# Running maximum of the attention scores: source of the rows and the release of their PSUM banks

A Trainium2 kernel in raw Bass, reviewed for correctness before it was run.

## The reference

~~~python
import numpy as np
import jax
import jax.numpy as jnp
def _softmax(x, axis=-1):
    return jax.nn.softmax(x, axis=axis)
def _gelu(x):
    return jax.nn.gelu(x, approximate=True)
def _silu(x):
    return jax.nn.silu(x)
def _sigmoid(x):
    return jax.nn.sigmoid(x)
def _layernorm(x, axis=-1, eps=1e-05):
    m = jnp.mean(x, axis=axis, keepdims=True)
    v = jnp.var(x, axis=axis, keepdims=True)
    return (x - m) / jnp.sqrt(v + eps)
def _scatter_add(tgt, idx, src, axis=0):
    return tgt.at[idx].add(src)
def _segment_sum(src, seg, n):
    return jax.ops.segment_sum(src, seg, n)
kernel_name = 'mk_seq_postln_d1_jaxref_r8_02b1c3'
def setup_inputs(seed: int=0):
    np.random.seed(seed)
    _w = jnp.asarray
    def _L0_attn_setup():
        import jax, jax.numpy as jnp
        import numpy as np
        B, S, D = (1, 256, 512)
        H = 32
        QL = 192
        KVL = 64
        DN = 128
        DR = 64
        DV = 128
        BASE = 10000.0
        FACTOR = 40.0
        BFAST, BSLOW = (32.0, 1.0)
        OLD_CTX = 4096.0
        MSCALE = 1.0
        def _yarn_inv_freq():
            freqs = 1.0 / BASE ** (jnp.arange(0, DR, 2, dtype=jnp.float32) / DR)
            wavelengths = 2.0 * jnp.pi / freqs
            ramp = jnp.clip((wavelengths / OLD_CTX - BSLOW) / (BFAST - BSLOW), 0.0, 1.0)
            scale = 1.0 - ramp + ramp * FACTOR
            return (freqs / scale, MSCALE)
        def _apply_rope(x, inv_freq, mscale):
            seq = x.shape[-2]
            pos = jnp.arange(seq, dtype=jnp.float32)
            f = jnp.concatenate([pos[:, None] * inv_freq[None, :]] * 2, axis=-1)
            cos = jnp.cos(f) * mscale
            sin = jnp.sin(f) * mscale
            half = DR // 2
            x1, x2 = (x[..., :half], x[..., half:])
            c1, c2 = (cos[:, :half], cos[:, half:])
            s2 = sin[:, half:]
            return jnp.concatenate([x1 * c1 - x2 * s2, x1 * s2 + x2 * c2], axis=-1)
        key = jax.random.key(seed)
        ks = jax.random.split(key, 10)
        def glorot(k, shape):
            lim = np.sqrt(6.0 / (shape[0] + shape[1])).astype(np.float32)
            return jax.random.uniform(k, shape, jnp.float32, -lim, lim)
        return {'hidden_states': jax.random.normal(ks[0], (B, S, D), jnp.float32), 'w_q_down': glorot(ks[1], (D, QL)), 'w_q_up_nope': glorot(ks[2], (QL, H * DN)), 'w_q_up_rope': glorot(ks[3], (QL, H * DR)), 'w_kv_down': glorot(ks[4], (D, KVL)), 'w_k_rope': glorot(ks[5], (D, DR)), 'w_uk': glorot(ks[6], (H * DN, KVL)), 'w_uv': glorot(ks[7], (H * DV, KVL)), 'w_out': glorot(ks[8], (H * DV, D))}
    _L0_attn_in = _L0_attn_setup()
    def _L0_ffn_setup():
        import jax, jax.numpy as jnp
        import numpy as np
        R = 16
        NUM_EXPERTS = 8
        TOP_K = 2
        LORA_ALPHA = 32
        SCALING = LORA_ALPHA / R
        key = jax.random.key(seed)
        ks = jax.random.split(key, 6)
        d_in, d_out = (512, 512)
        x = jax.random.normal(ks[0], (4, 256, d_in), dtype=jnp.float32)
        W_base = jax.random.normal(ks[1], (d_out, d_in), dtype=jnp.float32) * 0.02
        b_base = jax.random.normal(ks[2], (d_out,), dtype=jnp.float32) * 0.02
        W_router = jax.random.normal(ks[3], (NUM_EXPERTS, d_in), dtype=jnp.float32) * 0.01
        A = jax.random.normal(ks[4], (NUM_EXPERTS, R, d_in), dtype=jnp.float32) * 0.02
        B = jax.random.normal(ks[5], (NUM_EXPERTS, d_out, R), dtype=jnp.float32) * 0.02
        return {'x': x, 'W_base': W_base, 'b_base': b_base, 'W_router': W_router, 'A': A, 'B': B}
    _L0_ffn_in = _L0_ffn_setup()
    _d = {'L0_attn_hidden_states': _L0_attn_in['hidden_states'], 'L0_attn_w_q_down': _L0_attn_in['w_q_down'], 'L0_attn_w_q_up_nope': _L0_attn_in['w_q_up_nope'], 'L0_attn_w_q_up_rope': _L0_attn_in['w_q_up_rope'], 'L0_attn_w_kv_down': _L0_attn_in['w_kv_down'], 'L0_attn_w_k_rope': _L0_attn_in['w_k_rope'], 'L0_attn_w_uk': _L0_attn_in['w_uk'], 'L0_attn_w_uv': _L0_attn_in['w_uv'], 'L0_attn_w_out': _L0_attn_in['w_out'], 'L0_ffn_W_base': _L0_ffn_in['W_base'], 'L0_ffn_b_base': _L0_ffn_in['b_base'], 'L0_ffn_W_router': _L0_ffn_in['W_router'], 'L0_ffn_A': _L0_ffn_in['A'], 'L0_ffn_B': _L0_ffn_in['B']}
    _x0 = _d['L0_attn_hidden_states']
    _d['L0_attn_hidden_states'] = jax.random.normal(jax.random.fold_in(jax.random.key(seed), 1), (1, 1024, 512), dtype=_x0.dtype)
    del _x0
    return _d
def reference(L0_attn_hidden_states, L0_attn_w_q_down, L0_attn_w_q_up_nope, L0_attn_w_q_up_rope, L0_attn_w_kv_down, L0_attn_w_k_rope, L0_attn_w_uk, L0_attn_w_uv, L0_attn_w_out, L0_ffn_W_base, L0_ffn_b_base, L0_ffn_W_router, L0_ffn_A, L0_ffn_B):
    def _L0_attn_ref(hidden_states, w_q_down, w_q_up_nope, w_q_up_rope, w_kv_down, w_k_rope, w_uk, w_uv, w_out):
        import jax, jax.numpy as jnp
        import numpy as np
        B, S, D = (1, 256, 512)
        H = 32
        QL = 192
        KVL = 64
        DN = 128
        DR = 64
        DV = 128
        BASE = 10000.0
        FACTOR = 40.0
        BFAST, BSLOW = (32.0, 1.0)
        OLD_CTX = 4096.0
        MSCALE = 1.0
        def _yarn_inv_freq():
            freqs = 1.0 / BASE ** (jnp.arange(0, DR, 2, dtype=jnp.float32) / DR)
            wavelengths = 2.0 * jnp.pi / freqs
            ramp = jnp.clip((wavelengths / OLD_CTX - BSLOW) / (BFAST - BSLOW), 0.0, 1.0)
            scale = 1.0 - ramp + ramp * FACTOR
            return (freqs / scale, MSCALE)
        def _apply_rope(x, inv_freq, mscale):
            seq = x.shape[-2]
            pos = jnp.arange(seq, dtype=jnp.float32)
            f = jnp.concatenate([pos[:, None] * inv_freq[None, :]] * 2, axis=-1)
            cos = jnp.cos(f) * mscale
            sin = jnp.sin(f) * mscale
            half = DR // 2
            x1, x2 = (x[..., :half], x[..., half:])
            c1, c2 = (cos[:, :half], cos[:, half:])
            s2 = sin[:, half:]
            return jnp.concatenate([x1 * c1 - x2 * s2, x1 * s2 + x2 * c2], axis=-1)
        b, s, _ = hidden_states.shape
        c_q = hidden_states @ w_q_down
        q_nope = (c_q @ w_q_up_nope).reshape(b, s, H, DN).transpose(0, 2, 1, 3)
        q_rope = (c_q @ w_q_up_rope).reshape(b, s, H, DR).transpose(0, 2, 1, 3)
        c_kv = hidden_states @ w_kv_down
        k_rope = (hidden_states @ w_k_rope)[:, None]
        inv_freq, mscale = _yarn_inv_freq()
        q_rope = _apply_rope(q_rope, inv_freq, mscale)
        k_rope = _apply_rope(k_rope, inv_freq, mscale)
        wuk = w_uk.reshape(H, DN, KVL)
        q_lat = jnp.einsum('bhsd,hdr->bhsr', q_nope, wuk)
        scores = jnp.einsum('bhsr,btr->bhst', q_lat, c_kv) + jnp.einsum('bhsd,btd->bhst', q_rope, k_rope[:, 0])
        scores = scores / jnp.sqrt(jnp.float32(DN + DR))
        causal = jnp.tril(jnp.ones((s, s), dtype=bool))
        scores = jnp.where(causal, scores, jnp.finfo(scores.dtype).min)
        probs = jax.nn.softmax(scores, axis=-1)
        out_lat = jnp.einsum('bhst,btr->bhsr', probs, c_kv)
        wuv = w_uv.reshape(H, DV, KVL)
        out = jnp.einsum('bhsr,hdr->bhsd', out_lat, wuv)
        out = out.transpose(0, 2, 1, 3).reshape(b, s, H * DV)
        return out @ w_out
    def _L0_ffn_ref(x, W_base, b_base, W_router, A, B):
        import jax, jax.numpy as jnp
        import numpy as np
        R = 16
        NUM_EXPERTS = 8
        TOP_K = 2
        LORA_ALPHA = 32
        SCALING = LORA_ALPHA / R
        orig_shape = x.shape
        d_in = x.shape[-1]
        x_flat = x.reshape(-1, d_in)
        logits = x_flat @ W_router.T
        probs = jax.nn.softmax(logits, axis=-1)
        topk_probs, topk_idx = jax.lax.top_k(probs, TOP_K)
        topk_probs = topk_probs / jnp.sum(topk_probs, axis=-1, keepdims=True)
        onehot = jax.nn.one_hot(topk_idx, NUM_EXPERTS, dtype=x.dtype)
        combine = jnp.einsum('nk,nke->ne', topk_probs, onehot)
        h = jnp.einsum('nd,erd->ner', x_flat, A)
        hw = h * combine[:, :, None]
        expert_out = jnp.einsum('ner,eor->no', hw, B) * SCALING
        base_out = x_flat @ W_base.T + b_base
        out = base_out + expert_out
        return out.reshape(*orig_shape[:-1], W_base.shape[0])
    x = L0_attn_hidden_states
    x = _layernorm(x + _L0_attn_ref(x, L0_attn_w_q_down, L0_attn_w_q_up_nope, L0_attn_w_q_up_rope, L0_attn_w_kv_down, L0_attn_w_k_rope, L0_attn_w_uk, L0_attn_w_uv, L0_attn_w_out), axis=-1)
    x = _layernorm(x + _L0_ffn_ref(x, L0_ffn_W_base, L0_ffn_b_base, L0_ffn_W_router, L0_ffn_A, L0_ffn_B), axis=-1)
    return x
_drawn_inputs = setup_inputs
def setup_inputs(seed=0):
    import zlib
    import numpy as np
    out = dict(_drawn_inputs(seed))
    spreads = {}
    factors = {'L0_attn_w_q_down': 5.36,
     'L0_attn_w_q_up_nope': 8.0,
     'L0_attn_w_q_up_rope': 5.65,
     'L0_attn_w_k_rope': 5.573,
     'L0_attn_w_uk': 8.0,
     'L0_ffn_b_base': 3.244}
    for name, (base, spread) in spreads.items():
        noise = np.random.default_rng([zlib.crc32(name.encode()), seed]).standard_normal(out[name].shape)
        drawn = base * np.exp(spread * noise) if base else spread * noise
        out[name] = jnp.asarray(drawn.astype(out[name].dtype))
    for name, factor in factors.items():
        out[name] = (out[name] * factor).astype(out[name].dtype)
    return out
~~~

## The kernel before

This version passed the check below.

Parts that the change does not touch are left out, as marked.

~~~python
from contextlib import ExitStack
import concourse.bass as bass
from concourse import mybir
F32 = mybir.dt.float32
F32R = mybir.dt.float32r
BF16 = mybir.dt.bfloat16
ALU = mybir.AluOpType
ACT = mybir.ActivationFunctionType
AX_X = mybir.AxisListType.X
P = 128
S = 1024
D = 512
H = 32
QL = 192
R = 64
DN = 128
PAIRS = H // 2
T = S // P
KD = D // P
BANK = 512
NE, RANK = 8, 16
LORA_SCALE = 32 / RANK
EPS = 1e-5
SCALE = float(1.0 / (DN + R) ** 0.5)
ROW_W = [S - P * j for j in range(T)]
ROW_AT = [sum(ROW_W[:j]) for j in range(T)]
HEAD_COLS = sum(ROW_W)
CHUNKS = [(0,), (1, 2), (3, 4), (5, 6, 7)]
EARLY_ROWS = 5
EXP_B = {(0, 1): 0, (0, 4): 1, (1, 2): 2, (1, 6): 3}
CHUNK_OF = [c for j in range(T) for c in range(len(CHUNKS)) if j in CHUNKS[c]]
Z_AT, A_AT, B_AT, ST_W = 0, 128, 256, 384
LB_AFTER = 0
UNF = 16
BANKS = 6
PRE = [f"cq{part}_{c}" for part in (1, 2) for c in range(2)] + [f"k{n}_{c}" for c in range(2) for n in "zab"] \
    + ["v_0", "v_1", "m"] + [f"f{n}_{c}" for c in range(2) for n in "zab"]
def step_uses(g):
    s, f, p, o = g < PAIRS, g + 1 < PAIRS, 1 <= g <= PAIRS, g >= 2
    uses = []
    if s:
        uses += [f"row{h}{j}" for h in range(2) for j in range(T)]
    if f:
        uses += ["m"]
# ... lines 45 to 59 left out
def reader(name):
    if name.startswith("row"):
        return "row"
    return "act" if name[:2] in ("ka", "kb", "fa", "fb") or name[0] == "v" else "dve"
STEPS = PAIRS + 2
STEADY = 2
LOOP = (STEADY + 1, PAIRS - 3)
def plan():
    written, reads = {"row": 0, "job": 0}, {"row": 0, "act": 0, "dve": 0}
    holds = [None] * BANKS
    table = {}
    for g in [None, *range(STEPS)]:
        bank = 0
        for name in PRE if g is None else step_uses(g):
            wide = name.startswith("row") and ROW_W[int(name[-1])] > BANK
            if wide and bank % 2:
                bank += 1
            banks = [bank % BANKS] + [bank % BANKS + 1] * wide
            bank += 1 + wide
            who = reader(name)
            kind = "row" if who == "row" else "job"
            written[kind] += 1
            reads[who] += 1
            before = sorted({holds[b] for b in banks if holds[b]}, key=str)
            table[g, name] = (banks, written[kind], reads[who], before)
            for b in banks:
                holds[b] = (who, g, name)
    return table, dict(reads)
PLAN, ALL_READS = plan()
GROWTH = {who: sum(reader(u) == who for u in step_uses(STEADY)) for who in ("row", "act", "dve")}
GROWTH["job"] = GROWTH["act"] + GROWTH["dve"]
class Use:
    def __init__(self, g, name, back=0):
        fixed = g is None or isinstance(g, int)
        at = g if g is None else g - back if fixed else STEADY
        extra = None if fixed else g - (STEADY + back)
        self.banks, done, read, self.before = PLAN[at, name]
        self.bank = self.banks[0]
        self.who = reader(name)
        self.step, self.at = g, at
        kind = "row" if self.who == "row" else "job"
        self.done = done if fixed else extra * GROWTH[kind] + done
        self.read = read if fixed else extra * GROWTH[self.who] + read
    def frees(self):
        for who, g, name in self.before if self.step is None or isinstance(self.step, int) else \
                PLAN[STEADY + 1, self.name_of()][3]:
            if self.step is None or isinstance(self.step, int):
                yield who, Use(g, name).read
            else:
                yield who, Use(self.step, name, back=STEADY + 1 - g).read
    def name_of(self):
        return next(n for (g, n), v in PLAN.items() if g == self.at and v[0] is self.banks)
def build(nc, xT, xres, wq_down, wk, qw, ow, tables, ident, ident16, mask16, rank_tab, ffn_w, bias, out):
    with ExitStack() as ctx:
        def sb(name, shape, dt=F32):
            return ctx.enter_context(nc.sbuf_tensor(name, shape, dt))
        def ps(name, shape, dt=F32):
            return ctx.enter_context(nc.psum_tensor(name, shape, dt))
        def sem(name):
            return ctx.enter_context(nc.semaphore(name))
# ... lines 120 to 123 left out
        q_lo = sb("q_lo", [P, 2, S], F32R)
        turned = sb("turned", [P, BANK])
        fused = sb("fused", [P, 2, BANK])
        cos_sin = sb("cos_sin", [P, 2, S])
        c1_hi = sb("c1_hi", [P, S], F32R)
# ... lines 129 to 151 left out
        inv_col = sb("inv_col", [P, 2, T])
        bank_ps = ps("bank_ps", [P, BANKS, BANK])
        att_ps = ps("att_ps", [P, 2, BANK])
        max_dram = nc.dram_tensor("max_rows", (2, S), F32, kind="Internal").ap()
        inv_dram = nc.dram_tensor("inv_rows", (2, S), F32, kind="Internal").ap()
        def row(slot, j):
            return ring[:, slot, ROW_AT[j]:ROW_AT[j] + ROW_W[j]]
        flat = ring[:, :, :].rearrange("p a n -> p (a n)")
        at = [0]
# ... lines 161 to 168 left out
        HW = NE * RANK + NE
# ... lines 170 to 201 left out
        ld_id = sem("ld_id")
        ld_y = sem("ld_y")
        ld_qw = sem("ld_qw")
        ld_ow = sem("ld_ow")
        ld_ffn = sem("ld_ffn")
        max_written = sem("max_written")
        max_loaded = [sem("max_loaded_a"), sem("max_loaded_b")]
        inv_written = sem("inv_written")
        inv_loaded = sem("inv_loaded")
        job_done = sem("job_done")
        dve_read = sem("dve_read")
        act_read = sem("act_read")
        row_done = sem("row_done")
        row_copied = sem("row_copied")
        row_maxed = sem("row_maxed")
        centred = sem("centred")
        exped = sem("exped")
        summed = sem("summed")
        inv_ready = sem("inv_ready")
        att_done = sem("att_done")
        att_scaled = sem("att_scaled")
        att_hi_set = sem("att_hi_set")
        att_lo_set = sem("att_lo_set")
        n_hi_set = sem("n_hi_set")
        c_hi_set = sem("c_hi_set")
        rot_set = sem("rot_set")
        fused_set = sem("fused_set")
        qk_hi_set = sem("qk_hi_set")
        qk_lo_set = sem("qk_lo_set")
        st_rot_hi = sem("st_rot_hi")
        st_rot_lo = sem("st_rot_lo")
        st_lat_hi = sem("st_lat_hi")
        st_lat_lo = sem("st_lat_lo")
        y_set = sem("y_set")
        mean_linked = sem("mean_linked")
        spread_ready = sem("spread_ready")
        x1_set = sem("x1_set")
        x1_turned = sem("x1_turned")
        x1T_set = sem("x1T_set")
        hr_done = sem("hr_done")
        hr_set = sem("hr_set")
        logits_centred = sem("logits_centred")
        logits_exped = sem("logits_exped")
        hw_set = sem("hw_set")
        hw_turned = sem("hw_turned")
        hT_set = sem("hT_set")
        ff_done = sem("ff_done")
        x1b_set = sem("x1b_set")
        var_ready = sem("var_ready")
        sd_ready = sem("sd_ready")
        res_set = sem("res_set")
        out_written = sem("out_written")
        read_by = {"row": row_copied, "act": act_read, "dve": dve_read}
        def run_steps(eng, step):
            for g in range(LOOP[0]):
                step(g, g % 2)
            with eng.Fori(LOOP[0], LOOP[1], 2) as g:
                step(g, LOOP[0] % 2)
                step(g + 1, 1 - LOOP[0] % 2)
            for g in range(LOOP[1], STEPS):
                step(g, g % 2)
        def ffn_banks(rows, jobs):
            return [att_ps[:, 0, :], att_ps[:, 1, :], *jobs, *rows]
        def parts(g):
            if not isinstance(g, int):
                return True, True, True, True
            return g < PAIRS, g + 1 < PAIRS, 1 <= g <= PAIRS, g >= 2
        block = ctx.enter_context(nc.Block())
        @block.sync
        def _(sp):
            sp.dma_start(wqd_sb, wq_down).then_inc(ld_cq, 16)
            for k in range(KD):
                sp.dma_start(xT_sb[:, k, :], xT[:, k, :]).then_inc(ld_cq, 16)
            sp.dma_start(wk_sb, wk).then_inc(ld_k, 16)
            sp.dma_start(cos_sin[:, :, :], tables).then_inc(ld_tab, 16)
            sp.dma_start(qw_sb[:, :], qw[0, :, :]).then_inc(ld_qw, 16)
            sp.dma_start(id32[:, :], ident).then_inc(ld_id, 16)
            sp.dma_start(id16[:, :], ident16).then_inc(ld_id, 16)
            sp.dma_start(causal16[:, :], mask16).then_inc(ld_id, 16)
            sp.dma_start(ow_sb[:, :], ow[0, :, :]).then_inc(ld_ow, 16)
            sp.dma_start(y[:, :, :], xres.rearrange("(i p) d -> p i d", p=P)).then_inc(ld_y, 16)
            def values_of(*targets):
                return [t if isinstance(t, int) else sp.to_reg(t) for t in targets]
            def maxima(g, h):
                reduced, written, used = values_of(Use(g, f"t{'ab'[h]}_1").read,
                                                   (2 * g + h + 1) * UNF, (2 * g + h - 1) * T)
                sp.wait_ge(dve_read, reduced)
                sp.dma_start(max_dram[h, :].rearrange("(p i) -> p i", i=T), max_col[:, h, :]).then_inc(max_written, 16)
                sp.wait_ge(max_written, written)
                if not isinstance(g, int) or g > 0:
                    sp.wait_ge(centred, used)
                sp.dma_start(maxes[:, h, :], max_dram[h:h + 1, :].partition_broadcast(P).rearrange("p a s -> p (a s)")
                             ).then_inc(max_loaded[h], 16)
            def step(g, par):
                scores, queries, vals, _ = parts(g)
                if queries:
                    sp.wait_ge(st_lat_lo, g + 1)
                    sp.wait_ge(st_rot_hi, 2 * g + 2)
                    sp.wait_ge(st_rot_lo, 2 * g + 2)
                    src = qw[g + 1, :, :] if isinstance(g, int) else qw[bass.ds(g + 1, 1), :, :].rearrange("a p n -> p (a n)")
                    sp.dma_start(qw_sb[:, :], src).then_inc(ld_qw, 16)
                if scores:
                    maxima(g, 0)
                    maxima(g, 1)
                if vals:
                    ready0, ready1, written, split, n_made = values_of(2 * g - 1, 2 * g, g * (2 * UNF), g - 1, g)
                    sp.wait_ge(inv_ready, ready0)
                    sp.dma_start(inv_dram[0, :].rearrange("(p i) -> p i", i=T), inv_col[:, 0, :]).then_inc(inv_written, 16)
                    sp.wait_ge(inv_ready, ready1)
                    sp.dma_start(inv_dram[1, :].rearrange("(p i) -> p i", i=T), inv_col[:, 1, :]).then_inc(inv_written, 16)
                    if not isinstance(g, int) or g > 1:
                        sp.wait_ge(att_lo_set, split)
                    sp.wait_ge(inv_written, written)
                    for h in range(2):
                        sp.dma_start(att[R * h:R * h + R, :],
                                     inv_dram[h:h + 1, :].partition_broadcast(R).rearrange("p a s -> p (a s)")
                                     ).then_inc(inv_loaded, 16)
                    if scores:
                        sp.wait_ge(n_hi_set, g)
                        src = ow[g, :, :] if isinstance(g, int) else ow[bass.ds(g, 1), :, :].rearrange("a p n -> p (a n)")
                        sp.dma_start(ow_sb[:, :], src).then_inc(ld_ow, 16)
                if isinstance(g, int) and g == PAIRS:
                    sp.wait_ge(att_done, PAIRS - 1)
                    sp.wait_ge(summed, 2 * T * (PAIRS - 1))
                    n = KD * D + KD * HW + D
                    sp.dma_start(flat[:, 0:n], ffn_w).then_inc(ld_ffn, 16)
                    sp.dma_start(bias_sb, bias.partition_broadcast(P).rearrange("p a s -> p (a s)")).then_inc(ld_ffn, 16)
                    sp.dma_start(flat[:, n + D:n + D + T * NE], rank_tab).then_inc(ld_ffn, 16)
            run_steps(sp, step)
            for i in range(T):
                sp.wait_ge(res_set, i + 1)
                sp.dma_start(out[i * P:(i + 1) * P, :], res[:, i, :]).then_inc(out_written, 16)
            sp.wait_ge(out_written, 16 * T)
        @block.tensor
        def _(pe):
            def open_use(g, name):
                use = Use(g, name)
                for who, count in use.frees():
                    pe.wait_ge(read_by[who], count)
                return use
            def open_job(g, name):
                return bank_ps[:, open_use(g, name).bank, :]
            def queries(g, step_g, chunks):
                if 0 in chunks:
                    pe.wait_ge(st_rot_hi, 2 * g + 2)
                    pe.wait_ge(st_rot_lo, 2 * g + 2)
                    pe.wait_ge(st_lat_hi, 2 * g + 2)
                    pe.wait_ge(st_lat_lo, g + 1)
                    pe.wait_ge(dve_read, Use(step_g, "m").read)
                for c in chunks:
                    s0, s1 = c * BANK, (c + 1) * BANK
                    for name, col in (("z", Z_AT), ("a", A_AT), ("b", B_AT)):
                        o = open_job(step_g, f"f{name}_{c}")
                        w = slice(col, col + P)
                        passes = [(st1_hi[:, w], c1_hi[:, s0:s1]), (st1_hi[:, w], c1_lo[:, s0:s1]),
                                  (st1_lo[:, w], c1_hi[:, s0:s1]), (st2[:, w], c2_hh[:, s0:s1]),
                                  (st2[0:R, w], c2_lo[:, s0:s1])]
                        for n, (a, b) in enumerate(passes):
                            mm = pe.matmul(o, a, b, start=(n == 0), stop=(n == len(passes) - 1))
                        mm.then_inc(job_done, 1)
            def fuse_q(g, step_g):
                pe.wait_ge(ld_qw, UNF * (g + 1))
                o = open_job(step_g, "m")
                for n in range(4):
                    half, h = n // 2, n % 2
                    mm = pe.matmul(o[:, n * R:(n + 1) * R], qnT[h][:, half * P:(half + 1) * P], wuk[h],
                                   start=(n == 0), stop=(n == 3), skip_group_check=True)
                mm.then_inc(job_done, 1)
            def score_row(g, h, j):
                bank = open_use(g, f"row{h}{j}").bank
                chunks = 2 if ROW_W[j] > BANK else 1
                w = ROW_W[j] // chunks
                for c in range(chunks):
                    o = bank_ps[:, bank + c, 0:w]
                    q0 = P * j + c * w
                    kk = slice(P * j, P * j + P)
                    pe.matmul(o, key_hi[:, h, kk], q_hi[:, h, q0:q0 + w], start=True, stop=False)
                    pe.matmul(o, key_hi[:, h, kk], q_lo[:, h, q0:q0 + w], start=False, stop=False)
                    if c == 0:
                        pe.matmul(o[:, 0:P], id16[:, :], causal16[:, :], start=False, stop=False)
                    mm = pe.matmul(o, key_lo[:, h, kk], q_hi[:, h, q0:q0 + w], start=False, stop=True)
                mm.then_inc(row_done, 1)
            def turn(g, kind, h, src):
                v = src.rearrange("p (q i) -> p i q", i=T)
                for c in range(2):
                    o = open_job(g, f"{kind}{'ab'[h]}_{c}")
                    for i in range(4):
                        mm = pe.transpose(o[:, P * i:P * i + P], v[:, 4 * c + i, :], id32[:, :])
                    mm.then_inc(job_done, 1)
            def step(g, par):
                scores, queries_, vals, output = parts(g)
# ... lines 393 to 410 left out
                if output:
                    pe.wait_ge(att_hi_set, g - 1)
                    pe.wait_ge(att_lo_set, g - 1)
                    pe.wait_ge(n_hi_set, g - 1)
                    pe.wait_ge(dve_read, Use(g, "n", back=1).read)
                    outputs(0, 4)
                if scores:
                    pe.wait_ge(row_maxed, (2 * g + 1) * T)
                    turn(g, "t", 0, top[:, 0, :])
                    pe.wait_ge(row_maxed, (2 * g + 2) * T)
                    turn(g, "t", 1, top[:, 1, :])
                if queries_:
# ... lines 423 to 427 left out
                if vals:
# ... lines 429 to 433 left out
                    if output:
                        pe.wait_ge(att_scaled, g - 1)
                    slot = 2 * (1 - par)
                    for j in range(T):
                        if j == LB_AFTER:
# ... lines 439 to 441 left out
                        for c in range(2):
                            s0, s1 = max(c * BANK, P * j), (c + 1) * BANK
                            if s0 >= s1:
                                continue
                            for h in range(2):
                                mm = pe.matmul(att_ps[R * h:R * h + R, c, s0 - c * BANK:], values[:, j, :],
                                               row(slot + h, j)[:, s0 - P * j:s1 - P * j],
                                               start=(j == 0), stop=(j == 4 * c + 3))
                    mm.then_inc(att_done, 1)
            pe.wait_ge(ld_cq, 5 * UNF)
            for part in range(2):
                for c in range(2):
                    o = open_job(None, f"cq{part + 1}_{c}")
                    for k in range(KD):
                        mm = pe.matmul(o, wqd_sb[:, k, part * P:(part + 1) * P], xT_sb[:, k, c * BANK:(c + 1) * BANK],
                                       start=(k == 0), stop=(k == KD - 1))
                    mm.then_inc(job_done, 1)
            pe.wait_ge(ld_k, UNF)
            for c in range(2):
                for n, name in enumerate("zab"):
                    o = open_job(None, f"k{name}_{c}")
                    for k in range(KD):
                        mm = pe.matmul(o, wk_sb[:, k, n * P:(n + 1) * P], xT_sb[:, k, c * BANK:(c + 1) * BANK],
                                       start=(k == 0), stop=(k == KD - 1))
                    mm.then_inc(job_done, 1)
# ... lines 467 to 475 left out
            pe.wait_ge(c_hi_set, 4)
            pe.wait_ge(dve_read, Use(None, "cq2_1").read)
            queries(0, None, (0, 1))
            pe.wait_ge(ld_id, 3 * UNF)
            pe.wait_ge(act_read, Use(None, "v_1").read)
            run_steps(pe, step)
            rows = [bank_ps[:, n, :] for n in range(4)]
            jobs = [bank_ps[:, n, :] for n in (4, 5)]
            pe.wait_ge(dve_read, ALL_READS["dve"])
            for i in range(T):
                pe.wait_ge(x1_set, i + 1)
# ... lines 487 to 523 left out
        def _(act):
            def job(g, name):
                use = Use(g, name)
                act.wait_ge(job_done, use.done)
                return bank_ps[:, use.bank, :]
            def rotary_weights(g):
                act.wait_ge(ld_qw, UNF * (g + 1))
# ... lines 531 to 538 left out
            def queries(n, step_g, kind, hi):
                for c in range(2):
                    for h in range(2):
# ... lines 542 to 545 left out
                        act.wait_ge(rot_set, 4 * n + 2 * c + h + 1)
                        act.activation(fused[lat, h, :], o[lat, :], ACT.Copy).then_inc(act_read, 1)
                    for h in range(2):
                        act.wait_ge(fused_set, 4 * n + 2 * c + h + 1)
                        act.wait_ge(act_read, Use(step_g, f"{kind}{'ab'[h]}_{c}").read)
                        act.activation(hi[:, h, c * BANK:(c + 1) * BANK], fused[:, h, :], ACT.Copy
                                       ).then_inc(qk_hi_set, 1)
            def exp_chunk(head, slot, c):
                js = CHUNKS[c]
                act.wait_ge(centred, head * T + js[-1] + 1)
                part = ring[:, slot, ROW_AT[js[0]]:ROW_AT[js[-1]] + ROW_W[js[-1]]]
                act.activation(part, part, ACT.Exp, scale=SCALE).then_inc(exped, 1)
            def copy_row(g, h, j, slot):
                use = Use(g, f"row{h}{j}")
                act.wait_ge(row_done, use.done)
                w = ROW_W[j]
                if w > BANK:
                    src = bank_ps[:, use.bank:use.bank + 2, 0:w // 2]
                    dst = row(slot, j).rearrange("p (c w) -> p c w", c=2)
                else:
                    src, dst = bank_ps[:, use.bank, 0:w], row(slot, j)
                act.activation(dst, src, ACT.Copy).then_inc(row_copied, 1)
            def step(g, par):
                scores, queries_, vals, output = parts(g)
# ... lines 570 to 592 left out
            for part, hi in enumerate((c1_hi, c2_hh)):
                for c in range(2):
                    o = job(None, f"cq{part + 1}_{c}")
                    act.activation(hi[:, c * BANK:(c + 1) * BANK], o, ACT.Copy).then_inc(c_hi_set, 1)
            rotary_weights(0)
            queries(0, None, "k", key_hi)
            for c in range(2):
                o = job(None, f"v_{c}")
                act.activation(values[:, 4 * c:4 * c + 4, :], o[:, 0:4 * R].rearrange("p (i r) -> p i r", i=4), ACT.Copy
                               ).then_inc(act_read, 1)
            latent_weights(None)
            queries(1, None, "f", q_hi)
# ... lines 605 to 607 left out
            for i in range(T):
                act.wait_ge(x1_turned, i + 1)
                act.activation(x1T[:, :, i * P:(i + 1) * P], bank_ps[:, 4 + i % 2, :].rearrange("p (k s) -> p k s", k=KD),
                               ACT.Copy).then_inc(x1T_set, 1)
            act.wait_ge(logits_centred, 1)
            act.activation(small[1], small[0], ACT.Exp).then_inc(logits_exped, 1)
            for c in range(2):
                act.wait_ge(hw_turned, c + 1)
                act.activation(hT[:, c * BANK:(c + 1) * BANK], bank_ps[:, 2 + c, :], ACT.Copy
                               ).then_inc(hT_set, 1)
            for i in range(T):
# ... lines 619 to 621 left out
        def _(pool):
# ... lines 623 to 634 left out
            def queries(n, hi, lo):
                for c in range(2):
# ... lines 637 to 646 left out
                    for h in range(2):
                        pool.wait_ge(qk_hi_set, 4 * n + 2 * c + h + 1)
                        cols = slice(c * BANK, (c + 1) * BANK)
                        pool.tensor_tensor(lo[:, h, cols], fused[:, h, :], hi[:, h, cols].bitcast(F32), ALU.subtract
                                           ).then_inc(qk_lo_set, 1)
            def sum_head(head, h, slot, prev):
                acc = psum_p[:, h, :]
                if prev is not None:
                    pool.wait_ge(job_done, prev)
                for j in range(1, T):
                    pool.wait_ge(exped, head * len(CHUNKS) + CHUNK_OF[j] + 1)
                    if j > 1:
                        pool.wait_ge(summed, head * T + j)
                    before = row(slot, 0)[:, P:] if j == 1 else acc[:, P * j:]
                    pool.tensor_tensor(acc[:, P * j:], before, row(slot, j), ALU.add).then_inc(summed, 1)
                    if j == 1:
                        pool.tensor_copy(acc[:, 0:P], row(slot, 0)[:, 0:P]).then_inc(summed, 1)
            def step(g, par):
                scores, queries_, vals, output = parts(g)
                if output:
                    pool.wait_ge(att_hi_set, g - 1)
                    pool.tensor_tensor(att_lo[:, :], att[:, :], att_hi[:, :].bitcast(F32), ALU.subtract
                                       ).then_inc(att_lo_set, 1)
                if queries_:
                    rotary_weights(g + 1)
                if vals:
                    sum_head(2 * g - 1, 1, 2 * (1 - par) + 1, Use(g, "lb_1", back=1).done if output else None)
                    pool.wait_ge(summed, 2 * g * T)
                if queries_:
                    queries(g + 2, q_hi, q_lo)
                if scores:
                    sum_head(2 * g, 0, 2 * par, Use(g, "la_1").done if vals else None)
            rotary_weights(0)
            queries(0, key_hi, key_lo)
            queries(1, q_hi, q_lo)
            run_steps(pool, step)
            pool.wait_ge(ld_ffn, 3 * UNF)
            for i in range(T):
                pool.wait_ge(x1_set, i + 1)
                pool.tensor_tensor(res[:, i, :], y[:, i, :], bias_sb, ALU.add).then_inc(x1b_set, 1)
        @block.vector
        def _(dve):
            def job(g, name):
                use = Use(g, name)
                dve.wait_ge(job_done, use.done)
                return bank_ps[:, use.bank, :]
            def latent_weights(n, step_g):
                o = job(step_g, "m")
                dve.wait_ge(st_lat_hi, 2 * n + 2)
                low = slice(R, P)
                dve.tensor_tensor(lat_cols(st2[low, :]), o[low, P:2 * P].rearrange("p (a b) -> p a b", a=2),
                                  lat_cols(st2[low, :].bitcast(F32)), ALU.subtract).then_inc(st_lat_lo, 1)
                dve.tensor_tensor(lat_cols(st1_lo[:, :]), o[:, 0:P].rearrange("p (a b) -> p a b", a=2),
                                  lat_cols(st1_hi[:, :].bitcast(F32)), ALU.subtract).then_inc(dve_read, 1)
            def queries(n, step_g, kind, chunks=(0, 1)):
                for c in chunks:
                    cols = slice(c * BANK, (c + 1) * BANK)
                    o = job(step_g, f"{kind}z_{c}")
                    if c > 0 or not isinstance(n, int) or n > 0:
                        dve.wait_ge(fused_set, 4 * n + 2 * c)
                    dve.tensor_tensor(turned[:, :], o, cos_sin[:, 1, cols], ALU.mult).then_inc(dve_read, 1)
                    for h in range(2):
                        rot = slice(R * (1 - h), R * (1 - h) + R)
                        o = job(step_g, f"{kind}{'ab'[h]}_{c}")
                        if c > 0 or not isinstance(n, int) or n > 0:
                            dve.wait_ge(qk_lo_set, 4 * n + 2 * c + h - 1)
                        dve.tensor_tensor(fused[rot, h, :], o[rot, :], cos_sin[rot, 0, cols], ALU.mult
                                          ).then_inc(rot_set, 1)
            def max_row(g, h, j, slot):
                n = (2 * g + h) * T + j
                acc = top[:, h, :]
                dve.wait_ge(row_copied, n + 1)
                if j == 0:
                    dve.tensor_copy(acc[:, 0:P], row(slot, 0)[:, 0:P]).then_inc(row_maxed, 1)
                    return
                if j > 1:
                    dve.wait_ge(row_maxed, n)
                before = row(slot, 0)[:, P:] if j == 1 else acc[:, P * j:]
                dve.tensor_tensor(acc[:, P * j:], before, row(slot, j), ALU.max).then_inc(row_maxed, 1)
            def centre_row(head, h, j, slot):
                if j == 0:
                    dve.wait_ge(max_loaded[h], (head + 2 - h) * (UNF // 2))
                    dve.wait_ge(row_copied, (head + 1) * T)
                r = row(slot, j)
                dve.tensor_tensor(r, r, maxes[:, h, P * j:], ALU.subtract).then_inc(centred, 1)
            def reduce_turned(g, kind, h, col, op):
                for c in range(2):
                    o = job(g, f"{kind}{'ab'[h]}_{c}")
                    dve.tensor_reduce(col[:, h, 4 * c:4 * c + 4], o.rearrange("p (i t) -> p i t", i=4), AX_X, op
                                      ).then_inc(dve_read, 1)
            def invert(g, h):
                dve.wait_ge(dve_read, Use(g, f"l{'ab'[h]}_1").read)
                dve.reciprocal(inv_col[:, h, :], sum_col[:, h, :]).then_inc(inv_ready, 1)
            def add_output(g, lo, hi):
                for i in range(lo, hi):
                    o = job(g, f"o_{i}")
                    dve.tensor_tensor(y[:, i, :], y[:, i, :], o, ALU.add).then_inc(dve_read, 1)
            def step(g, par):
                scores, queries_, vals, output = parts(g)
                a_slot, b_slot, old_b = 2 * par, 2 * par + 1, 2 * (1 - par) + 1
                for j in range(T):
                    if scores:
                        max_row(g, 0, j, a_slot)
                    if vals and j > 0 and EARLY_ROWS + j - 1 < T:
                        centre_row(2 * g - 1, 1, EARLY_ROWS + j - 1, old_b)
                    if output and j == 3:
                        dve.wait_ge(att_done, g - 1)
                        dve.wait_ge(inv_loaded, (g - 1) * 2 * UNF)
                        dve.tensor_tensor(att[:, :], att[:, :], att_ps[:, :, :].rearrange("p c n -> p (c n)"), ALU.mult
                                          ).then_inc(att_scaled, 1)
                if scores:
                    for j in range(T):
                        max_row(g, 1, j, b_slot)
                if queries_:
                    latent_weights(g + 1, g)
                if vals:
                    reduce_turned(g, "l", 0, sum_col, ALU.add)
                    invert(g, 0)
                if output:
                    add_output(g, 0, 4)
                if scores:
                    reduce_turned(g, "t", 0, max_col, ALU.max)
                    reduce_turned(g, "t", 1, max_col, ALU.max)
                if queries_:
                    queries(g + 2, g, "f", (0,))
                if output:
                    add_output(g, 4, 8)
                if queries_:
                    queries(g + 2, g, "f", (1,))
                if scores:
                    for j in range(3):
                        centre_row(2 * g, 0, j, a_slot)
                if vals:
                    o = job(g, "n")
                    dve.wait_ge(n_hi_set, g)
                    dve.tensor_tensor(n_lo[:, :], o, n_hi[:, :].bitcast(F32), ALU.subtract).then_inc(dve_read, 1)
                    reduce_turned(g, "l", 1, sum_col, ALU.add)
                    invert(g, 1)
# ... lines 785 to 790 left out
            for part, (hi, lo) in enumerate(((c1_hi, c1_lo), (c2_hh, c2_lo))):
                for c in range(2):
                    o = job(None, f"cq{part + 1}_{c}")
                    n += 1
                    dve.wait_ge(c_hi_set, n)
                    rows = slice(0, P if part == 0 else R)
                    cols = slice(c * BANK, (c + 1) * BANK)
                    dve.tensor_tensor(lo[rows, cols], o[rows, :], hi[rows, cols].bitcast(F32), ALU.subtract
                                      ).then_inc(dve_read, 1)
            dve.wait_ge(ld_tab, UNF)
            queries(0, None, "k")
# ... lines 802 to 806 left out
            def link(ins):
                linked[0] += 1
                ins.then_inc(mean_linked, 1)
                dve.wait_ge(mean_linked, linked[0])
            dve.wait_ge(dve_read, ALL_READS["dve"])
            link(dve.memset(eps_sb, EPS))
            for i in range(T):
# ... lines 814 to 821 left out
            for i in range(T):
                dve.wait_ge(hr_done, i + 1)
                dve.tensor_copy(hr[:, i, :], bank_ps[:, i % 4, 0:HW]).then_inc(hr_set, 1)
            dve.wait_ge(hr_set, T)
            def over(t):
# ... lines 827 to 829 left out
            top1, total, inv_total, at1, top2, at2 = thin[2:8]
            link(dve.tensor_reduce(top1, logits, AX_X, ALU.max))
            dve.tensor_tensor(centred_l, logits, over(top1), ALU.subtract).then_inc(logits_centred, 1)
            dve.wait_ge(logits_exped, 1)
# ... lines 834 to 837 left out
            def take_largest(values_, largest, place, chosen):
                link(dve.tensor_reduce(largest, values_, AX_X, ALU.max))
                link(dve.tensor_tensor(is_top, values_, over(largest), ALU.is_equal))
                link(dve.tensor_tensor(ranked, is_top, rank_sb, ALU.mult))
                link(dve.tensor_reduce(place, ranked, AX_X, ALU.max))
                link(dve.tensor_tensor(chosen, rank_sb, over(place), ALU.is_equal))
            take_largest(probs, top1, at1, first)
# ... lines 845 to 856 left out
            ins.then_inc(hw_set, 1)
            ff_banks = ffn_banks([bank_ps[:, n, :] for n in range(4)], [bank_ps[:, n, :] for n in (4, 5)])
            def finish(i):
                dve.wait_ge(sd_ready, i + 1)
# ... lines 861 to 872 left out
def kernel(**inputs):
# ... lines 874 to 901 left out
    tables = np.stack([np.tile(cos, (4, 1)), np.concatenate([-sin, sin, -sin, sin], 0)], 1).astype(f32)
    import ml_dtypes
    t = np.arange(128)
    arrays = {
# ... lines 906 to 914 left out
        "in_rank": np.tile(np.arange(8, 0, -1).astype(f32), (128, 8)),
# ... lines 916 to 923 left out
    args = [nc.dram_tensor(k, v.shape, mb.dt.from_np(v.dtype), kind="ExternalInput").ap() for k, v in arrays.items()]
    out = nc.dram_tensor("out", (1024, 512), mb.dt.float32, kind="ExternalOutput").ap()
# ... lines 926 to 929 left out
~~~

## The change

The change shortens the path from a score row to its running maximum. VectorE now takes each row straight from the PSUM banks as soon as TensorE signals `row_done`, instead of waiting for ScalarE to copy the row into the ring. The banks then have two readers, so TensorE waits on both `row_copied` and `row_maxed` before it reuses a row's bank. Only row 1 still reads row 0 from the ring, under its own `row_copied` wait.

~~~diff
--- before.py
+++ after.py
@@ -250,9 +250,9 @@
         var_ready = sem("var_ready")
         sd_ready = sem("sd_ready")
         res_set = sem("res_set")
         out_written = sem("out_written")
-        read_by = {"row": row_copied, "act": act_read, "dve": dve_read}
+        read_by = {"row": (row_copied, row_maxed), "act": (act_read,), "dve": (dve_read,)}
         def run_steps(eng, step):
             for g in range(LOOP[0]):
                 step(g, g % 2)
             with eng.Fori(LOOP[0], LOOP[1], 2) as g:
@@ -336,9 +336,10 @@
         def _(pe):
             def open_use(g, name):
                 use = Use(g, name)
                 for who, count in use.frees():
-                    pe.wait_ge(read_by[who], count)
+                    for read in read_by[who]:
+                        pe.wait_ge(read, count)
                 return use
             def open_job(g, name):
                 return bank_ps[:, open_use(g, name).bank, :]
             def queries(g, step_g, chunks):
@@ -713,17 +714,23 @@
                         dve.tensor_tensor(fused[rot, h, :], o[rot, :], cos_sin[rot, 0, cols], ALU.mult
                                           ).then_inc(rot_set, 1)
             def max_row(g, h, j, slot):
                 n = (2 * g + h) * T + j
+                use = Use(g, f"row{h}{j}")
                 acc = top[:, h, :]
-                dve.wait_ge(row_copied, n + 1)
+                dve.wait_ge(row_done, use.done)
                 if j == 0:
-                    dve.tensor_copy(acc[:, 0:P], row(slot, 0)[:, 0:P]).then_inc(row_maxed, 1)
+                    dve.tensor_copy(acc[:, 0:P], bank_ps[:, use.bank, 0:P]).then_inc(row_maxed, 1)
                     return
+                if j == 1:
+                    dve.wait_ge(row_copied, n)
                 if j > 1:
                     dve.wait_ge(row_maxed, n)
-                before = row(slot, 0)[:, P:] if j == 1 else acc[:, P * j:]
-                dve.tensor_tensor(acc[:, P * j:], before, row(slot, j), ALU.max).then_inc(row_maxed, 1)
+                split = 2 if ROW_W[j] > BANK else 1
+                before, after = [t.rearrange("p (c w) -> p c w", c=split) for t in (
+                    row(slot, 0)[:, P:] if j == 1 else acc[:, P * j:], acc[:, P * j:])]
+                fresh = bank_ps[:, use.bank:use.bank + split, 0:ROW_W[j] // split]
+                dve.tensor_tensor(after, before, fresh, ALU.max).then_inc(row_maxed, 1)
             def centre_row(head, h, j, slot):
                 if j == 0:
                     dve.wait_ge(max_loaded[h], (head + 2 - h) * (UNF // 2))
                     dve.wait_ge(row_copied, (head + 1) * T)
~~~

## The check

The check is the build for the chip, then a run in the instruction-level simulator with its race detector on. The run must end, and the outputs must be finite and agree with the reference within bounds. The ways it can end:

A. it passes
B. a data race: two accesses to the same memory (SBUF, PSUM or DRAM) that nothing orders, a PSUM bank conflict among them
C. a semaphore race: a wait that different increments can meet, or an increment or clear that is not ordered with a wait and can change what the wait sees
D. deadlock or hang: instructions wait on each other for ever, whether the build finds the cycle, the simulator stops, or the run times out
E. NaN or inf turns up in an output or on the way
F. wrong values: finite, but they differ from the reference by more than the check allows
G. a read of memory that was never written or still holds another tile's data, or an access out of bounds
H. the build refuses the kernel: no space, an operand or instruction that the hardware rules do not allow, or a check of the builder such as low-precision accumulation
I. the chip stops the program with an error

## The review, before the run

**Bank reuse.** `open_use` now waits on `(row_copied, row_maxed)` with the same count. Both semaphores rise once per row, in the order (g, h, j), so after row n each stands at n + 1. Row widths are 1024, 896, 768, 640, 512, 384, 256 and 128. Each head therefore takes banks [0,1], [2,3], [4,5], [0,1], 2, 3, 4, 5. Row 3 waits for row 0, rows 4 and 5 for row 1, and head 1 row 0 for head 0 row 3. TensorE cannot overwrite a bank that VectorE still reads. Safe.

**Counts in the rolled loop.** A step has 16 rows, so `use.done` equals 16g + 8h + j + 1, the old n + 1. Rows come first in `step_uses` and `bank` restarts at 0 each step, so their bank numbers are constant. Safe.

**Deadlock.** TensorE now depends on VectorE's progress through the rows. Before `max_row(g, 0, 4)`, VectorE can stop at `dve.wait_ge(att_done, g - 1)` and at `inv_loaded`. Both are fed by step g-1 work, which precedes step g's rows on TensorE. The `centre_row` calls between the rows use j of 5 to 7 and do not wait. No cycle is visible.

**Ring and `top`.** For j == 1, `dve.wait_ge(row_copied, n)` with n = head·T + 1 covers row 0. `centre_row` has its own `row_copied` wait for (head + 1)·T, so the lost transitive wait does no harm. `top` is rewritten only after VectorE has consumed the previous step's "t" transposes. For j > 1 the `row_maxed` wait covers the accumulator. Safe.

**Shapes and operand rules.** A wide row is split in two halves of 512, 448, 384 or 320 columns, which matches the `w` of `score_row`. The rearranged `before` and `after` have the same [P, c, w]. For j == 0 the first 128 columns lie in the first bank. Each `tensor_tensor` has only one PSUM input. All bytes read have been written by the matmuls.

**Numerics.** The maximum may be taken before any rounding done by the ring copy. Softmax does not depend on the shift, so a tiny difference cancels.

**Two readers of one bank: the least trusted place.** `copy_row` on ScalarE does `act.wait_ge(row_done, use.done)` and reads `bank_ps[:, use.bank:use.bank + 2, 0:w // 2]`. `max_row` on VectorE now does `dve.wait_ge(row_done, use.done)` and reads the same banks over all 128 partitions. One TensorE increment releases both engines, and nothing orders them.

At g = 0, h = 0, j = 0, `row_done` reaching 1 starts ScalarE on banks 0 and 1 and VectorE on bank 0. For j ≥ 2 the only other VectorE wait is on its own `row_maxed`. The j == 1 wait concerns row 0's copy, so row 1 still races with its own copy.

There is no data hazard, since both accesses are reads. However, the Trainium skill's "PSUM — Partial Sum Buffer" page says that two engines on one bank and quadrant collide, ScalarE read against VectorE read included, with wrong data and an error status.

Elsewhere the visible code keeps the two engines apart on a shared bank. ScalarE waits on `rot_set` before its half of the "a" and "b" banks. VectorE waits on `c_hi_set`, `st_lat_hi` and `n_hi_set` before its read. The old `row_copied` wait held VectorE behind ScalarE's copy of the row here, though VectorE then read the row from the ring.

A race detector that treats a PSUM bank as the contended unit reports this at the first rows. If it only looks for pairs with a write, the version passes. A repair would make VectorE wait for `row_copied` at n + 1 before its PSUM read, or use banks that only one engine reads at a time.

Chances: A 0.32, B 0.60, C 0.01, D 0.03, E 0.005, F 0.01, G 0.005, H 0.015, I 0.005.

Forecast: B

## The result

The version failed with a data race.

~~~text
PsumBankConflict: PSUM bank conflict (core 0): Activation READ(bank_ps) and the earlier DVE READ(bank_ps) both use PSUM bank 0, partitions 0-31, and nothing orders them: the earlier instruction is DVE instruction #19 and engine Activation is only synchronized with DVE instructions through #18. Two engines may not access one 2048-byte PSUM bank within the same 32-partition quadrant at the same time, reads included and whether or not their bytes overlap (here partitions 0-127 on DVE and 0-127 on Activation): the bank is one single-ported RAM per partition and the hardware does not arbitrate. On trn2 the NEFF runs to completion and NRT reports TRAINIUM_NC_ERROR_TYPE_PSUM_COLLISION (NRT_EXEC_COMPLETED_WITH_ERR, code 1004), a colliding read can return corrupted data and a colliding Activation or DVE write is mostly dropped; measured for every pairing of a PE write, an Activation read or write and a DVE read or write in one block, clean across quadrants and across banks. Order the two with a semaphore wait, or put them on different banks. (neuron-cc's scheduler fences such pairs, in a pass concourse does not run; Tile serializes the accesses to each PSUM bank.)
Prior Instruction I-5057 : DVE TensorCopy wait:S[row_done]>=1 out=[dt.float32@top_set:[[2048, 128], [1, 128]]] in=[dt.float32@bank_ps_set:[[3072, 128], [1, 128]]]  update:S[row_maxed]++1
Current Instruction I-3279 : ACT Activation wait:S[row_done]>=1 out=[dt.float32@ring_set:[[18432, 128], [1, 1024]]] in=[dt.float32@bank_ps_set:[[3072, 128], [1, 1024]], 0, 1, 0] func=ActivationFunctionType.Copy  update:S[row_copied]++1
~~~

## The repair

A later version passed the same check. Against the failing version:

~~~diff
--- before.py
+++ after.py
@@ -245,19 +245,19 @@
         hw_set = sem("hw_set")
         hw_turned = sem("hw_turned")
         hT_set = sem("hT_set")
         ff_done = sem("ff_done")
         x1b_set = sem("x1b_set")
         var_ready = sem("var_ready")
         sd_ready = sem("sd_ready")
         res_set = sem("res_set")
         out_written = sem("out_written")
-        read_by = {"row": (row_copied, row_maxed), "act": (act_read,), "dve": (dve_read,)}
+        read_by = {"row": row_maxed, "act": act_read, "dve": dve_read}
         def run_steps(eng, step):
             for g in range(LOOP[0]):
                 step(g, g % 2)
             with eng.Fori(LOOP[0], LOOP[1], 2) as g:
                 step(g, LOOP[0] % 2)
                 step(g + 1, 1 - LOOP[0] % 2)
             for g in range(LOOP[1], STEPS):
                 step(g, g % 2)
         def ffn_banks(rows, jobs):
@@ -331,20 +331,19 @@
             for i in range(T):
                 sp.wait_ge(res_set, i + 1)
                 sp.dma_start(out[i * P:(i + 1) * P, :], res[:, i, :]).then_inc(out_written, 16)
             sp.wait_ge(out_written, 16 * T)
         @block.tensor
         def _(pe):
             def open_use(g, name):
                 use = Use(g, name)
                 for who, count in use.frees():
-                    for read in read_by[who]:
-                        pe.wait_ge(read, count)
+                    pe.wait_ge(read_by[who], count)
                 return use
             def open_job(g, name):
                 return bank_ps[:, open_use(g, name).bank, :]
             def queries(g, step_g, chunks):
                 if 0 in chunks:
                     pe.wait_ge(st_rot_hi, 2 * g + 2)
                     pe.wait_ge(st_rot_lo, 2 * g + 2)
                     pe.wait_ge(st_lat_hi, 2 * g + 2)
                     pe.wait_ge(st_lat_lo, g + 1)
@@ -711,24 +710,22 @@
                         o = job(step_g, f"{kind}{'ab'[h]}_{c}")
                         if c > 0 or not isinstance(n, int) or n > 0:
                             dve.wait_ge(qk_lo_set, 4 * n + 2 * c + h - 1)
                         dve.tensor_tensor(fused[rot, h, :], o[rot, :], cos_sin[rot, 0, cols], ALU.mult
                                           ).then_inc(rot_set, 1)
             def max_row(g, h, j, slot):
                 n = (2 * g + h) * T + j
                 use = Use(g, f"row{h}{j}")
                 acc = top[:, h, :]
-                dve.wait_ge(row_done, use.done)
+                dve.wait_ge(row_copied, n + 1)
                 if j == 0:
                     dve.tensor_copy(acc[:, 0:P], bank_ps[:, use.bank, 0:P]).then_inc(row_maxed, 1)
                     return
-                if j == 1:
-                    dve.wait_ge(row_copied, n)
                 if j > 1:
                     dve.wait_ge(row_maxed, n)
                 split = 2 if ROW_W[j] > BANK else 1
                 before, after = [t.rearrange("p (c w) -> p c w", c=split) for t in (
                     row(slot, 0)[:, P:] if j == 1 else acc[:, P * j:], acc[:, P * j:])]
                 fresh = bank_ps[:, use.bank:use.bank + split, 0:ROW_W[j] // split]
                 dve.tensor_tensor(after, before, fresh, ALU.max).then_inc(row_maxed, 1)
             def centre_row(head, h, j, slot):
                 if j == 0:
~~~

## Which parts matter

Each of these was run through the same check:

- only the part of the repair at lines 720 to 720 (from `dve.wait_ge(row_done, use.done)`) of the failing version: passed the check
- only the part of the repair at lines 724 to 725 (from `if j == 1:`) of the failing version: failed with a data race, as before

## Why

**The fault.** Before the change, ScalarE was the only reader of a score row's PSUM banks. VectorE took the row from the ring in SBUF after `dve.wait_ge(row_copied, n + 1)`. The change moved VectorE's read into PSUM and replaced that wait with `dve.wait_ge(row_done, use.done)`. `copy_row` on ScalarE waits for the same event: `act.wait_ge(row_done, use.done)`. One increment by TensorE therefore releases two engines onto one bank, and no semaphore runs between them for that row.

**How the message arises.** Both printed instructions carry `wait:S[row_done]>=1`. `row_done` rises once per row, so `use.done` is 1 only for g = 0, h = 0, j = 0. That row is 1024 wide and holds banks 0 and 1.

ScalarE's instruction is the copy of the whole row: it writes 1024 columns into the ring and updates `row_copied`. VectorE's instruction is the j == 0 `tensor_copy`. It reads 128 columns from the same tensor, writes `top` and updates `row_maxed`.

Both span partitions 0-127 and both touch bank 0. In this simulation VectorE's read came first. ScalarE had waited on nothing that follows it, so the detector found the pair unordered and stopped there. Rows j ≥ 1 have the same pattern by reading. The printed message names only the first pair.

**The added TensorE wait.** `read_by["row"] = (row_copied, row_maxed)` protects the bank from TensorE's next write. It orders each reader against the writer, and does not order the two readers against each other.

**What the repair does.** The decisive line is `dve.wait_ge(row_copied, n + 1)` at the top of `max_row`. That part alone passed the check. It delays VectorE's PSUM read until ScalarE's copy of the same row is complete.

The opposite order is also closed. ScalarE reads that bank again only after TensorE has written a later row or job into it, and TensorE waits on `row_maxed` before that write. This is a real ordering and not a way of silencing the detector.

**What the rest does.** Deleting the j == 1 `dve.wait_ge(row_copied, n)` is tidying, because n + 1 implies n. As the only part it failed as before, which fits the code: the reported pair is at j == 0.

The return to single semaphores in `read_by`, with `row_maxed` for rows, is also simplification. Once VectorE's maximum follows the copy, `row_maxed` at n + 1 implies `row_copied` at n + 1. The run with only the decisive line kept both waits and passed. The full repair kept one and passed. The `read_by` edit alone was not run, and by reading it adds no order between the two readers.

**The price.** VectorE waits for ScalarE's copy again, so the early start at `row_done` is gone. For the running maximum, VectorE still reads the rows from PSUM, apart from the part of row 0 that it takes from the ring at row 1.

**Not settled.** No timing is shown, so what the change or the repair costs is unknown. A scheme in which the two engines read different banks at any moment, and so overlap, was not run.

## On a chip

It would very likely do harm on a chip. The Trainium skill's "PSUM — Partial Sum Buffer" page reports that a ScalarE read overlapping a VectorE read of one bank and quadrant raises `PSUM_COLLISION` with status 1004 and mostly returns wrong data, which here would enter the ring or the maximum. This kernel was not run on a chip, so whether the two reads overlap in time at any given row is not shown.

## The review in hindsight

The review forecast the right letter and the right place. The deciding step was to set the two waits side by side: `act.wait_ge(row_done, use.done)` and `dve.wait_ge(row_done, use.done)`. It concluded that "One TensorE increment releases both engines, and nothing orders them."

It worked this out at g = 0, h = 0, j = 0 on bank 0, which is the pair the tool reported. It also did not let the widened TensorE wait stand in for an order between the readers. It cleared that wait only for the question it answers, which is reuse of the bank.

Its main doubt was whether the detector counts a pair of reads. The page it cited says reads against reads are included, and other reads in the file wait for the other engine first, so more weight on B was justified. The first repair it offered, `row_copied` at n + 1 before the PSUM read, is the line that passed alone.

## What to carry to other kernels

When a change gives a PSUM bank a second reading engine, look for a semaphore between the two readers as well as between each reader and the next writer. Two waits on the same producer count do not by themselves order the readers, and overlapping reads of one bank and quadrant by two engines collide, as a read and a write do. Here, making the second reader wait for the first reader's completion on the same row removed the conflict, and the writer's wait on the second reader then covered the first. Before dropping a wait on that ground, check that each link of the chain counts the same use of the bank.
